# A change to a kernel

A Trainium2 kernel in raw Bass. Each change is traced through the code before it is run; then its result is given, and at the end why.

## The inputs

From the reference program:

~~~python
kernel_name = 'mk_vit_tower_cls_d1_tok_img768_r4_23d01a'
~~~

The reference program's inputs, by name, type and shape:

~~~text
x: float32 [64, 3, 112, 112]
cls_tok: float32 [1, 1, 192]
L0_tok_W: float32 [3840, 192]
L0_tok_b: float32 [192]
L0_tok_gamma: float32 [192]
L0_tok_beta: float32 [192]
L0_attn_Wq: float32 [192, 96]
L0_attn_Wk: float32 [192, 96]
L0_attn_Wv: float32 [192, 192]
L0_attn_Wgk1: float32 [192, 16]
L0_attn_Wgk2: float32 [16, 96]
L0_attn_bgk2: float32 [96]
L0_attn_Wg: float32 [192, 192]
L0_attn_o_norm_w: float32 [16]
L0_attn_Wo: float32 [192, 192]
L0_ffn_f_know: float32 [128, 192, 128]
L0_ffn_r_know: float32 [128, 128, 192]
L0_ffn_W_fk: float32 [192, 64]
L0_ffn_b_fk: float32 [64]
L0_ffn_W_rk: float32 [192, 64]
L0_ffn_b_rk: float32 [64]
L0_ffn_emb_fk: float32 [128, 64]
L0_ffn_emb_rk: float32 [128, 64]
~~~

## The kernel

This version passes the check below. Parts that the changes do not touch are left out, as marked.

~~~python
from contextlib import ExitStack
import numpy as np
import concourse.bass as bass
from concourse import mybir
from concourse.alu_op_type import AluOpType as ALU
ACT = mybir.ActivationFunctionType
F32, BF16 = mybir.dt.float32, mybir.dt.bfloat16
I32, U32, U16 = mybir.dt.int32, mybir.dt.uint32, mybir.dt.uint16
AX = mybir.AxisListType
EXP_LN_SET = 6
B, C, HW, PATCH = 64, 3, 112, 16
GRID = HW // PATCH
NPATCH = GRID * GRID
T = NPATCH + 1
D, KD, H = 192, 96, 12
HK, HV = KD // H, D // H
LR = 16
DH = D // 2
PAIRS = B // 2
ROWS = 2 * T
# ... lines 21 to 28 left out
NTOK = B * T
NTILE = NTOK // 128
NN, R, DS, TOPK = 128, 128, 64, 4
# ... lines 32 to 37 left out
def vit_kernel(nc, x, cls_tok, tok_W, tok_b, tok_gamma, tok_beta, Wq, Wk, Wv, Wgk1, Wgk2, bgk2, Wg,
# ... lines 39 to 45 left out
    with ExitStack() as top:
        def sbt(name, shape, dt=F32):
            return top.enter_context(nc.sbuf_tensor(name, shape, dt))
        know = sbt("know", [128, NN * 2 * R])
        ident = sbt("ident", [128, 128])
        mhalf = sbt("mhalf", [128, 32])
        psum = [top.enter_context(nc.psum_tensor(f"bank{i}", [128, 512], F32)) for i in range(8)]
        sems = {}
        def S(name):
            if name not in sems:
                sems[name] = top.enter_context(nc.semaphore(name))
            return sems[name]
        def hold(eng, name, value, who):
            eng.wait_ge(S(name), value)
            eng.sem_inc(S(f"passed_{who}"), 1)
        K = dict(nc=nc, S=S, hold=hold, know=know, ident=ident, mhalf=mhalf, psum=psum, h1_d=h1_d, xs_d=xs_d,
                 hp_d=hp_d, hs_d=hs_d, op_d=op_d, out_d=out_d)
        part1(K, x, cls_tok, tok_W, tok_b, tok_gamma, tok_beta, Wq, Wk, Wv, Wgk1, Wgk2, bgk2, Wg, o_norm_w, Wo,
              f_know)
        part2(K, f_know, r_know, W_fk, b_fk, W_rk, b_rk, emb_fk, emb_rk)
NCHUNK = (PAIRS - 2) // 2
KCH = 5
NMASK = 9
TAIL = NCHUNK * KCH
def part1(K, x, cls_tok, tok_W, tok_b, tok_gamma, tok_beta, Wq, Wk, Wv, Wgk1, Wgk2, bgk2, Wg, o_norm_w, Wo,
          f_know):
    nc, know, ident, mhalf, psum = (K[k] for k in ("nc", "know", "ident", "mhalf", "psum"))
    h1_d, xs_d, hs_d = K["h1_d"], K["xs_d"], K["hs_d"]
    with ExitStack() as ctx:
        def sb(name, shape, dt=F32):
            return ctx.enter_context(nc.sbuf_tensor(name, shape, dt))
        S, hold = K["S"], K["hold"]
        tail0 = TAIL * 2 * R
        h_res = know[:, tail0:tail0 + PAIRS * D].rearrange("p (i d) -> p i d", d=D)
        gate = know[0:DH, tail0 + PAIRS * D:tail0 + PAIRS * (D + 2 * ROWS)].rearrange("p (i k c) -> p i k c", k=2, c=ROWS)
        stage = know[:, 0:5 * HALF * D].rearrange("p (s v e) -> p s v e", s=5, v=HALF)
        zeros = sb("zeros", [128, 512])
        weff = sb("weff", [2 * KC, HALF, D])
        raw = sb("raw", [KC, 2, 2, GRID, XW])
        img = sb("img", [2 * KC, 2, 2, GRID, HW])
        wq = sb("wq", [DH, 2, KD]); wk = sb("wk", [DH, 2, KD])
        wgk = sb("wgk", [DH, 2, KD]); wgk1T = sb("wgk1T", [LR, 2, DH])
        wgk1 = sb("wgk1", [DH, 2, LR]); wgk2 = sb("wgk2", [LR, KD])
        wv = sb("wv", [DH, 2, D]); wg = sb("wg", [DH, 2, D]); wo = sb("wo", [DH, 2, D])
        onw = sb("onw", [DH, 1]); bgk = sb("bgk", [KD, 1])
        tokb = sb("tokb", [128, D]); gam = sb("gam", [128, D]); bet = sb("bet", [128, D])
        causal = sb("causal", [128, T])
        headm = sb("headm", [KD, H])
        carry = sb("carry", [KD, 2, T])
        s0 = sb("s0", [128, D]); st6 = sb("st6", [128, 2, 6]); mv = sb("mv", [128, 2, 2])
        rs0 = sb("rs0", [128, 1]); rs1 = sb("rs1", [128, 1]); ve = sb("ve", [128, 2])
        xn0 = sb("xn0", [128, D]); xg = sb("xg", [128, D]); xn = sb("xn", [ROWS, D])
        hnT = sb("hnT", [DH, 2, 2, 64])
        zz = sb("zz", [KD, ROWS]); mz = sb("mz", [KD, ROWS]); az = sb("az", [KD, ROWS]); ez = sb("ez", [KD, ROWS])
        lz = sb("lz", [KD, ROWS]); gl = sb("gl", [KD, 2, T]); gs = sb("gs", [KD, 2, T])
        dd = sb("dd", [KD, 2, T]); dc = sb("dc", [KD, 2, T]); eq = sb("eq", [KD, ROWS]); ek = sb("ek", [KD, ROWS])
        qt = sb("qt", [KD, 2, T]); kt = sb("kt", [KD, 2, 2, 64]); qx = sb("qx", [KD, 2, 2, H, T])
        vv = sb("vv", [128, 2, H, 2, HV]); att = sb("att", [128, 2, H, T])
        sq = sb("sq", [T, H * 2 * HV]); ms = sb("ms", [T, H * 2]); mse = sb("mse", [T, H * 2]); rso = sb("rso", [T, H * 2])
        on = sb("on", [T, 2, D]); eg = sb("eg", [DH, 2 * ROWS]); eg1 = sb("eg1", [DH, 2 * ROWS])
# ... lines 106 to 112 stand in the diff
                body(t, t % 2, lambda d, t=t: 0 <= t - d < N, t)
            with eng.Fori(0, (N - T0) // 2) as j:
                for u in range(2):
                    body(T0 + u + 2 * j, u, lambda d: True, T0)
            for t in range(N, N + DEPTH):
                body(t, t % 2, lambda d, t=t: 0 <= t - d < N, t)
        @block.sync
        def _(eng):
            eng.wait_ge(S("cleared"), 1)
            n = 0
            for s, (u0, v0) in enumerate(SH):
                for c in range(C):
                    wsrc = tok_W[(s * C + c) * PATCH * PATCH:(s * C + c + 1) * PATCH * PATCH, :].rearrange(
                        "(i j) e -> i j e", j=PATCH)
                    nlo = HALF - v0
                    p = c * WIN + u0
                    eng.dma_start(stage[p:p + PATCH, s, v0:HALF, :], wsrc[:, 0:nlo, :]).then_inc(S("w_in"), 16)
                    eng.dma_start(stage[KC + p:KC + p + PATCH, s, 0:PATCH - nlo, :],
                                  wsrc[:, nlo:PATCH, :]).then_inc(S("w_in"), 16)
                    n += 2
            assert n == 30
            xr = x.rearrange("b c (y u) w -> c u b y w", u=PATCH)
            def load_rows(i, u):
                for b in range(2):
                    src = xr[:, :, bass.ds(i * 2 + b, 1), :, :]
                    for c in range(C):
                        p = c * WIN
                        eng.dma_start(raw[p + 1:p + 17, u, b, :, 1:1 + HW], src[c, :, 0]).then_inc(S(f"rows{u}"), 16)
                    eng.dma_start(raw[0:KC:WIN, u, b, 1:GRID, 1:1 + HW],
                                  src[:, PATCH - 1, 0, 0:GRID - 1, :]).then_inc(S(f"rows{u}"), 16)
                    eng.dma_start(raw[WIN - 1:KC:WIN, u, b, 0:GRID - 1, 1:1 + HW],
                                  src[:, 0, 0, 1:GRID, :]).then_inc(S(f"rows{u}"), 16)
            def spread(i, u, first):
                hold(eng, f"rows{u}", 160 + (i // 2 * 160 if isinstance(i, int) else (i - u) * 80), "sp")
                if not first:
                    hold(eng, "tok", i - 1, "sp")
                for half in range(2):
                    n = HW if half == 0 else XW - HALF
                    eng.dma_start(img[half * KC:(half + 1) * KC, u, :, :, 0:n],
                                  raw[:, u, :, :, half * HALF:half * HALF + n]).then_inc(S(f"img{u}"), 16)
            eng.wait_ge(S("img_clear"), 2)
            load_rows(0, 0)
            load_rows(1, 1)
            spread(0, 0, True)
            spread(1, 1, True)
            eng.wait_ge(S("img0"), 32)
            load_rows(2, 0)
            eng.wait_ge(S("weff_done"), 1)
            eng.wait_ge(S("cst"), 9)
            def clear(dst, j, n=8):
                flat = dst.rearrange("(p r) d -> p (r d)", p=128)
                total = flat.shape[1]
                per = total // NCHUNK // 8 * 8
                m = per // n if n > 1 else total - NCHUNK * per
                eng.dma_start(flat[:, bass.ds(j * per, n * m)].rearrange("p (n m) -> p n m", n=n),
                              zeros[:, 0:m].unsqueeze(1).to_broadcast([128, n, m])).then_inc(S("zeroed"), 16)
            def chunk(j, last):
                for u in range(2):
                    i = 2 * j + 2 + u
                    if u == 0 or not last:
                        hold(eng, f"img{1 - u}", 16 * i + (16 if u else 0), "sp")
                        load_rows(i + 1, 1 - u)
                    spread(i, u, False)
                    if u == 0:
                        for half in range(2):
                            eng.dma_start(know[0:DH, bass.ds(j * (KCH * 2 * R), KCH * 2 * R)].rearrange(
                                              "p (n k r) -> p n k r", k=2, r=R)[:, :, half, :],
                                          f_know[bass.ds(j * KCH, KCH), half * DH:(half + 1) * DH, :].rearrange("n p r -> p n r")
# ... lines 181 to 189 left out
            eng.wait_ge(S("h1"), N)
            h1v = h1_d.rearrange("(i b t) d -> b t i d", b=2, t=T)
            for b in range(2):
                eng.dma_start(h1v[b, 1:T], h_res[b * NPATCH:(b + 1) * NPATCH, :, :]).then_inc(S("h1_out"), 16)
                eng.dma_start(h1v[b, 0:1], h_res[PROWS + b:PROWS + b + 1, :, :]).then_inc(S("h1_out"), 16)
# ... lines 195 to 198 left out
        def _(eng):
# ... lines 200 to 204 left out
            eng.memset(ident[:, :], 0.0).then_inc(S("cst"), 1)
# ... lines 206 to 208 left out
            eng.memset(kt[:, :, :, :], 0.0).then_inc(S("cst"), 1)
            eng.memset(vv[:, :, :, :, :], 0.0).then_inc(S("cst"), 1)
            eng.memset(hnT[:, :, :, :], 0.0).then_inc(S("cst"), 1)
# ... lines 212 to 220 left out
            masked(ident[:, :], ALU.not_equal, 1.0, 0, -1, 1)
            masked(headm[:, :], ALU.is_ge, 0.0, 0, -HK, 1)
            masked(headm[:, :], ALU.is_ge, 0.0, HK - 1, HK, -1)
# ... lines 224 to 229 left out
            eng.memset(carry[:, :, NPATCH:T], 0.0).then_inc(S("masks"), 1)
# ... lines 231 to 233 left out
            def tick(t, u, has, first):
# ... lines 235 to 237 left out
                if has(0):
# ... lines 239 to 241 left out
                    power(rs1[0:ROWS, :], ve[0:ROWS, 1:2], 1, "rs1")
                if has(1):
                    i = t - 1
                    eng.wait_ge(S("qt"), i + 1)
                    if first >= 3:
                        eng.wait_ge(S("scores"), i - 1)
                    for b in range(2):
                        eng.tensor_tensor(qx[:, 1 - u, b, :, :], qt[:, b, :].unsqueeze(1).to_broadcast([KD, H, T]),
                                          headm[:, :].unsqueeze(2).to_broadcast([KD, H, T]),
                                          ALU.mult).then_inc(S("qx"), 1)
            ticks(eng, tick)
        @block.scalar
        def _(eng):
# ... lines 255 to 259 left out
            eng.dma_start(h_res[PROWS:ROWS, :, :],
                          cls_tok.rearrange("a b d -> a (b d)").unsqueeze(1).to_broadcast([2, PAIRS, D])).then_inc(S("ld"), 16)
            for dst, src in ((wq, Wq), (wk, Wk), (wv, Wv), (wg, Wg), (wo, Wo), (wgk1, Wgk1)):
                eng.dma_start(dst[:, :, :], src.rearrange("(k p) n -> p k n", p=DH)).then_inc(S("ld"), 16)
            eng.dma_start(wgk2[:, :], Wgk2).then_inc(S("ld"), 16)
            eng.dma_start(bgk[:, :], bgk2.rearrange("(p o) -> p o", o=1)).then_inc(S("ld"), 16)
            for h in range(KD // HV):
                eng.dma_start(onw[h * HV:(h + 1) * HV, :], o_norm_w.rearrange("(p o) -> p o", o=1)).then_inc(S("ld"), 16)
            def tick(t, u, has, first):
                if has(1):
                    i = t - 1
                    eng.wait_ge(S("T1"), i + 1)
                    if first >= 2:
                        eng.wait_ge(S("proj"), i)
                    src = ps_T[0:DH, 0:2 * ROWS].rearrange("p (k c) -> p k c", k=2)
                    eng.activation(hnT[:, :, :, 0:NPATCH], src[:, :, 0:PROWS].rearrange("p k (b t) -> p k b t", b=2),
                                   ACT.Copy).then_inc(S("hnT"), 1)
                    eng.activation(hnT[:, :, :, NPATCH], src[:, :, PROWS:ROWS], ACT.Copy).then_inc(S("hnT"), 1)
                if has(1):
                    i = t - 1
                    gk = ps_qkg[0:KD, 2 * ROWS:3 * ROWS]
# ... lines 281 to 295 left out
                    eng.activation(eg[:, :], ps_vg[0:DH, D:D + 2 * ROWS], ACT.Exp, scale=-1.0).then_inc(S("eg"), 1)
# ... lines 297 to 302 left out
                if has(3):
# ... lines 304 to 307 left out
                    eng.activation(sq[:, :], ps_o[0:T, 0:2 * D], ACT.Square).then_inc(S("sq"), 1)
                if has(1):
                    i = t - 1
                    eng.wait_ge(S("dc"), i + 1)
                    if first >= 2:
                        eng.wait_ge(S("qt"), i)
                        eng.wait_ge(S("kt"), i)
                    flat = dc[:, :, :].rearrange("p b t -> p (b t)")
                    eng.activation(ek[:, :], flat, ACT.Exp, scale=-1.0 / GATE_DIV).then_inc(S("ek"), 1)
                    eng.activation(eq[:, :], flat, ACT.Exp, scale=1.0 / GATE_DIV).then_inc(S("eq"), 1)
            ticks(eng, tick)
        @block.vector
        def _(eng):
            eng.wait_ge(S("w_in"), 480)
            for n in range(4):
                a = stage[0:2 * KC, 0] if n == 0 else weff[:, :, :]
                if n:
                    eng.wait_ge(S("wsum"), n)
                eng.tensor_tensor(weff[:, :, :], a, stage[0:2 * KC, n + 1], ALU.add).then_inc(S("wsum"), 1)
            eng.wait_ge(S("wsum"), 4)
            eng.wait_ge(S("ld"), 16 * 18)
            eng.wait_ge(S("masks"), NMASK)
            eng.tensor_scalar(wo[:, :, :], wo[:, :, :], onw[:, 0:1], None, ALU.mult).then_inc(S("weff_done"), 1)
            eng.wait_ge(S("w1T"), 1)
            eng.tensor_copy(wgk1T[:, :, :], ps_T[0:LR, 0:D].rearrange("p (k c) -> p k c", k=2)).then_inc(S("w1Tc"), 1)
            eng.wait_ge(S("wgkps"), 1)
            eng.tensor_copy(wgk[:, :, :], ps_T[0:DH, 0:2 * KD].rearrange("p (k c) -> p k c", k=2)).then_inc(S("wgk"), 1)
            def norm_stats(src, rows, l, i):
                eng.bn_stats(st6[0:rows, l, :], src).then_inc(S(f"st{l}"), 1)
                hold(eng, f"st{l}", i + 1, "dve")
                eng.bn_aggr(mv[0:rows, l, :], st6[0:rows, l, :]).then_inc(S(f"mv{l}"), 1)
                eng.wait_ge(S(f"mv{l}"), i + 1)
                eng.tensor_scalar(ve[0:rows, l:l + 1], mv[0:rows, l, 1:2], EPS, None, ALU.add).then_inc(S(f"ve{l}"), 1)
            def tick(t, u, has, first):
                if has(0):
                    i = t
                    eng.wait_ge(S("tok"), i + 1)
                    eng.tensor_tensor(s0[0:PROWS, :], ps_tok[0:PROWS, 0:D], tokb[0:PROWS, :], ALU.add).then_inc(S("s0"), 1)
                    hold(eng, "s0", i + 1, "dve")
                    norm_stats(s0[0:PROWS, :], PROWS, 0, i)
                if has(4):
                    i = t - 4
                    eng.wait_ge(S("rso"), i + 1)
                    if first >= 5:
                        eng.wait_ge(S("T2"), i)
                    eng.tensor_tensor(on[:, :, :].rearrange("p b (h v) -> p h b v", h=H),
                                      ps_o[0:T, 0:2 * D].rearrange("p (h b v) -> p h b v", h=H, b=2),
                                      rso[:, :].rearrange("p (h b) -> p h b", h=H).unsqueeze(3).to_broadcast([T, H, 2, HV]),
                                      ALU.mult).then_inc(S("on"), 1)
                if has(0):
                    i = t
                    eng.wait_ge(S("rs0"), i + 1)
                    eng.tensor_scalar(xn0[0:PROWS, :], s0[0:PROWS, :], mv[0:PROWS, 0, 0:1], rs0[0:PROWS, 0:1],
                                      ALU.subtract, ALU.mult).then_inc(S("xn0"), 1)
                    eng.wait_ge(S("xn0"), i + 1)
                    eng.tensor_tensor(xg[0:PROWS, :], xn0[0:PROWS, :], gam[0:PROWS, :], ALU.mult).then_inc(S("xg"), 1)
                    eng.wait_ge(S("xg"), i + 1)
# ... lines 365 to 370 stand in the diff
                    eng.tensor_scalar(mz[:, :], zz[:, :], 0.0, None, ALU.min).then_inc(S("mz"), 1)
                    eng.wait_ge(S("mz"), i + 1)
                    eng.wait_ge(S("lz"), i + 1)
                    eng.tensor_tensor(gl[:, :, :].rearrange("p b t -> p (b t)"), mz[:, :], lz[:, :],
                                      ALU.subtract).then_inc(S("gl"), 1)
                    eng.wait_ge(S("gl"), i + 1)
                    eng.tensor_tensor(gl[:, :, 0:1], gl[:, :, 0:1], gl[:, :, NPATCH:T], ALU.add).then_inc(S("gl2"), 1)
                    eng.wait_ge(S("gl2"), i + 1)
                    eng.tensor_tensor_scan(gs[:, :, :].rearrange("p b t -> p (b t)"),
                                           carry[:, :, :].rearrange("p b t -> p (b t)"),
                                           gl[:, :, :].rearrange("p b t -> p (b t)"), 0.0, ALU.mult,
                                           ALU.add).then_inc(S("gs"), 1)
                    eng.wait_ge(S("gs"), i + 1)
                    eng.tensor_tensor(dd[:, :, :], gs[:, :, :], gs[:, :, T // 2 - 1:T // 2].to_broadcast([KD, 2, T]),
                                      ALU.subtract).then_inc(S("dd"), 1)
                    eng.wait_ge(S("dd"), i + 1)
                    if first >= 2:
                        eng.wait_ge(S("eq"), i)
                    eng.tensor_scalar(dc[:, :, :], dd[:, :, :], -CLAMP, CLAMP, ALU.max, ALU.min).then_inc(S("dc"), 1)
                if has(0):
                    i = t
                    eng.wait_ge(S("rs1"), i + 1)
                    if first >= 1:
# ... lines 394 to 399 stand in the diff
                    if first >= 6:
                        eng.wait_ge(S("wo"), i - 1)
                    src = ps_T[0:DH, 256:256 + 2 * ROWS].rearrange("p (k b t) -> p k b t", k=2, b=2)
                    gv = gate[:, bass.ds(i, 1), :, :].rearrange("p o k (b t) -> p (o k) b t", b=2)
                    dst = oT[:, u, :, :]
                    eng.tensor_tensor(dst[:, :, 0:PROWS].rearrange("p k (b t) -> p k b t", b=2), src[:, :, :, 0:NPATCH],
                                      gv[:, :, :, 0:NPATCH], ALU.mult).then_inc(S("oT"), 1)
                    eng.tensor_tensor(dst[:, :, PROWS:ROWS], src[:, :, :, NPATCH], gv[:, :, :, NPATCH],
                                      ALU.mult).then_inc(S("oT"), 1)
                if has(3):
                    i = t - 3
                    eng.wait_ge(S("sq"), i + 1)
                    eng.tensor_reduce(ms[:, :], sq[:, :].rearrange("p (g v) -> p g v", v=HV), AX.X,
                                      ALU.add).then_inc(S("ms"), 1)
                    eng.wait_ge(S("ms"), i + 1)
# ... lines 415 to 433 stand in the diff
                    eng.reciprocal(sg[:, :], eg1[:, :]).then_inc(S("sg"), 1)
                if has(1):
                    i = t - 1
                    eng.wait_ge(S("sg"), i + 1)
                    eng.wait_ge(S("vv"), 2 * i + 2)
                    eng.tensor_tensor(gate[:, bass.ds(i, 1), :, :].rearrange("p o k c -> p (o k) c"), ps_vg[0:DH, D:D + 2 * ROWS].rearrange("p (k c) -> p k c", k=2),
                                      sg[:, :].rearrange("p (k c) -> p k c", k=2), ALU.mult).then_inc(S("gate"), 1)
                if has(2):
                    i = t - 2
                    if first >= 4:
                        eng.wait_ge(S("pv"), i - 1)
                    eng.wait_ge(S("scores"), i + 1)
                    for n, bank in enumerate((ps_sa, ps_sb)):
                        eng.tensor_tensor(att[:, u, 6 * n:6 * n + 6, :],
# ... lines 448 to 458 stand in the diff
            eng.wait_ge(S("weff_done"), 1)
            for k in range(2):
                last = eng.transpose(ps_T[0:LR, k * DH:(k + 1) * DH], wgk1[:, k, :], ident[0:DH, 0:DH])
            last.then_inc(S("w1T"), 1)
            eng.wait_ge(S("w1Tc"), 1)
            for k in range(2):
                last = eng.matmul(ps_T[0:DH, k * KD:(k + 1) * KD], wgk1T[:, k, :], wgk2[:, :], start=True, stop=True)
            last.then_inc(S("wgkps"), 1)
# ... lines 467 to 481 stand in the diff
                    if first >= 1:
                        eng.wait_ge(S("s0"), i)
                    for v in range(HALF):
# ... lines 485 to 490 stand in the diff
                    if first >= 2:
                        eng.wait_ge(S("qt"), i)
                        eng.wait_ge(S("kt"), i)
                    for slot, w in ((2, wgk), (1, wk), (0, wq)):
                        for k in range(2):
                            last = eng.matmul(ps_qkg[0:KD, slot * ROWS:(slot + 1) * ROWS], w[:, k, :], hnT[:, k, :, 0:T],
                                              start=(k == 0), stop=(k == 1))
                    last.then_inc(S("gkps"), 1)
                    if first >= 2:
                        eng.wait_ge(S("gate"), i)
                        eng.wait_ge(S("vv"), 2 * i)
                    for m in range(2):
                        for k in range(2):
                            eng.matmul(ps_vg[0:DH, D + m * ROWS:D + (m + 1) * ROWS], wg[:, k, m * DH:(m + 1) * DH],
                                       hnT[:, k, :, 0:T], start=(k == 0), stop=(k == 1))
                    for k in range(2):
                        last = eng.matmul(ps_vg[:, 0:D], hnT[:, k, :, :], wv[:, k, :], start=(k == 0), stop=(k == 1))
                    last.then_inc(S("proj"), 1)
                if has(3):
                    i = t - 3
                    eng.wait_ge(S("att"), 2 * i + 2)
                    eng.wait_ge(S("vv"), 2 * i + 2)
                    if first >= 4:
                        eng.wait_ge(S("on"), i)
                    for h in range(H):
                        last = eng.matmul(ps_o[0:T, h * 2 * HV:(h + 1) * 2 * HV], att[:, 1 - u, h, :],
                                          vv[:, 1 - u, h, :, :], start=True, stop=True)
                    last.then_inc(S("pv"), 1)
                if has(4):
                    i = t - 4
                    hold(eng, "on", i + 1, "pe")
                    if first >= 5:
                        hold(eng, "oT", 2 * i, "pe")
                    for b in range(2):
                        for k in range(2):
                            c = 256 + k * ROWS + b * T
                            last = eng.transpose(ps_T[0:DH, c:c + T], on[:, b, k * DH:(k + 1) * DH], ident[0:T, 0:T])
                    last.then_inc(S("T2"), 1)
                if has(2):
                    i = t - 2
                    eng.wait_ge(S("qx"), 2 * i + 2)
                    eng.wait_ge(S("kt"), i + 1)
                    if first >= 3:
                        eng.wait_ge(S("att"), 2 * i)
                    for b in range(2):
                        for n, bank in enumerate((ps_sa, ps_sb)):
# ... lines 537 to 550 stand in the diff
    h1_d, out_d = K["h1_d"], K["out_d"]
    sorted_in = (K["xs_d"], K["hs_d"])
    sorted_out = (K["hp_d"], K["op_d"])
    width_in, width_out = (D, R), (R, D)
    NT4 = NG * GQ
    HT = NT4 // 2
    IDX, EXPS, ZS, REC = 0, 8, 16, 18
    with ExitStack() as ctx:
        def sb(name, shape, dt=F32):
            return ctx.enter_context(nc.sbuf_tensor(name, shape, dt))
        h1c = sb("h1c", [128, NTILE, D]); hn2 = sb("hn2", [128, NTILE, D])
        rank = sb("rank", [128, NTILE, 2 * NN], U16)
        rec = sb("rec", [128, REC]); recs = sb("recs", [128, NTILE, REC])
        wcat = sb("wcat", [DH, 2, 2 * DS]); bcat = sb("bcat", [2 * DS, 1])
        emb = sb("emb", [128, 2, 2 * DS]); embT = sb("embT", [2 * DS, 2, NN])
        esq = sb("esq", [128, DS]); ess = sb("ess", [128, 2]); enr = sb("enr", [128, 2]); einv = sb("einv", [128, 2])
        phalf = sb("phalf", [128, 2])
        colI = sb("colI", [128, NN], I32); col = sb("col", [128, NN]); colb = sb("colb", [128, NN], BF16)
        rowI = sb("rowI", [128, 2], I32); row = sb("row", [128, 2])
        before = sb("before", [128, 128], BF16)
        upto = sb("upto", [128, 128], BF16)
        onesf = sb("onesf", [128, NN])
        st6 = sb("st6b", [128, 6]); mv = sb("mvb", [128, 2]); ve = sb("veb", [128, 1]); rs = sb("rsb", [128, 1])
        xn2 = sb("xn2", [128, D]); hT2 = sb("hT2", [DH, 2, 128]); qT = sb("qT", [2 * DS, 128])
        lg = sb("lg", [128, 2, NN]); m8 = sb("m8", [128, 2, 8]); i8 = sb("i8", [128, 2, 8], U32)
        negm = sb("negm", [128, 2]); junk = sb("junk", [128, NN])
        oh = sb("oh", [128, TOPK, 2, NN], BF16)
        se = sb("se", [128, NTILE, 2]); zs = sb("zs", [128, NTILE, 2]); rw = sb("rw", [128, NTILE, 2])
        wts = sb("wts", [128, NTILE, 2, TOPK])
        cI = sb("cI", [128, 2, NN], I32); cS = sb("cS", [128, 2, NN], I32); ntl = sb("ntl", [128, 2, NN])
        incl = sb("incl", [128, 2, NN]); off0 = sb("off0", [128, 2, NN]); off = sb("off", [128, 2, NN])
        eidc = sb("eidc", [128, 2, 2]); eid = sb("eid", [1, 2, NT4], I32)
        ro = sb("ro", [128, NN]); pj = sb("pj", [128, NN]); posf = sb("posf", [128, TOPK])
        posI = sb("posI", [128, 2, 2, TOPK], I32); pos_all = sb("pos_all", [128, NTILE, 2, TOPK], I32)
        gposI = sb("gposI", [128, 2, TOPK], I32)
        rows_out = sb("rows_out", [128, 2, D])
        pjs = sb("pjs", [128, TOPK, NN])
        block = ctx.enter_context(nc.Block())
        N, T0 = NTILE, 5
        def ticks(eng, body, depth, n=N, t0=T0):
            for t in range(t0):
                body(t, t % 2, lambda d, t=t: 0 <= t - d < n, t)
            with eng.Fori(0, (n - t0) // 2) as j:
                for u in range(2):
                    body(t0 + u + 2 * j, (t0 + u) % 2, lambda d: True, t0)
            for t in range(n, n + depth):
                body(t, t % 2, lambda d, t=t: 0 <= t - d < n, t)
        G0 = 4
        free = hn2[:, :, :].rearrange("p n d -> p (n d)")
        spare = lambda n: free[:, n * 2 * GQ * D:(n + 1) * 2 * GQ * D].rearrange("p (u q d) -> p u q d", u=2, d=D)
        xg, eo, got = spare(0), spare(1), spare(2)
        free1 = h1c[:, :, :].rearrange("p n d -> p (n d)")
        xT = free1[:, 0:2 * GQ * 256].rearrange("p (u c) -> p u c", u=2)
        at = 2 * GQ * 256
        acc = free1[:, at:at + TOPK * D].rearrange("p (j d) -> p j d", d=D)
        at += TOPK * D
        resid = free1[:, at:at + 2 * D].rearrange("p (u d) -> p u d", d=D)
# ... lines 608 to 614 left out
        def _(eng):
            eng.dma_start(h1c[:, :, :], h1_d.rearrange("(n p) d -> p n d", p=128)).then_inc(S("h1c"), 16)
            for half in range(2):
                eng.dma_start(know[0:DH, TAIL * 2 * R:].rearrange("p (n k r) -> p n k r", k=2, r=R)[:, :, half, :],
                              f_know[TAIL:NN, half * DH:(half + 1) * DH, :].rearrange("n p r -> p n r")
# ... lines 620 to 622 left out
            for r in range(2):
                for u in range(2):
                    eng.wait_ge(S(f"scat{r}{u}"), 64 * ((N + 1 - u) // 2))
                def tick(t, u, has, first, r=r):
                    if has(0):
                        if first >= 2:
                            hold(eng, f"xTp{r}", t - 1, "sp")
                        eng.dma_start(xg_of(r, u), group_rows(sorted_in[r], t)).then_inc(S(f"rows_in{r}{u}"), 16)
                    if has(2):
                        g = t - 2
                        hold(eng, f"eoA{r}", g + 1, "sp")
                        hold(eng, f"eoV{r}", g + 1, "sp")
# ... lines 635 to 642 left out
            def tick(t, u, has, first):
                if has(0):
                    if first >= 2:
                        hold(eng, "y", t - 1, "sp")
                    eng.dma_start(resid[:, u, :], h1_d[bass.ds(t * 128, 128), :]).then_inc(S(f"resid{u}"), 16)
                if has(1):
                    i = t - 1
                    hold(eng, "y", i + 1, "sp")
                    eng.dma_start(out_d[bass.ds(i * 128, 128), :], rows_out[:, 1 - u, :]).then_inc(S(f"out{1 - u}"), 16)
            ticks(eng, tick, 1)
            for u in range(2):
                eng.wait_ge(S(f"out{u}"), 16 * ((N + 1 - u) // 2))
        @block.gpsimd
        def _(eng):
# ... lines 657 to 678 left out
            def scatter(r, u, n_pos, n_rows, row_sem, dram, width):
                hold(eng, f"pos{r}", n_pos, "pool")
                hold(eng, row_sem, n_rows, "pool")
# ... lines 682 to 696 left out
            def tick(t, u, has, first):
                if has(0):
                    hold(eng, "gpos", t + 1, "pool")
                    if first >= 2:
                        hold(eng, "mix", 4 * (t - 1), "pool")
# ... lines 702 to 707 left out
            def tick(t, u, has, first):
                if has(0):
                    hold(eng, "gpos", N + t + 1, "pool")
                    if first >= 2:
                        hold(eng, "y", t - 1, "pool")
# ... lines 713 to 715 left out
        def _(eng):
            eng.wait_ge(S("emb0"), 1)
            for r, (W, bias, e) in enumerate(((W_fk, b_fk, emb_fk), (W_rk, b_rk, emb_rk))):
                cols = slice(r * DS, (r + 1) * DS)
                eng.dma_start(wcat[:, :, cols], W.rearrange("(k p) n -> p k n", p=DH)).then_inc(S("ld2"), 16)
# ... lines 721 to 731 left out
            def tick(t, u, has, first):
# ... lines 733 to 743 left out
                if has(0):
# ... lines 745 to 747 left out
                    eng.activation(hT2[:, :, :], psum[2][0:DH, 0:256].rearrange("p (k c) -> p k c", k=2),
# ... lines 749 to 775 left out
            for r in range(2):
                def tick(t, u, has, first, r=r):
                    if has(0):
# ... lines 779 to 781 left out
                        eng.activation(xT[0:DH if r == 0 else 128, u, 0:512 if r == 0 else 256],
                                       psum[0][0:DH if r == 0 else 128, 0:512 if r == 0 else 256],
# ... lines 784 to 794 left out
        def _(eng):
# ... lines 796 to 800 left out
            eng.tensor_scalar(einv[:, :], enr[:, :], 1e-8, None, ALU.add).then_inc(S("einv"), 1)
# ... lines 802 to 804 left out
            for r in range(2):
                eng.tensor_scalar(emb[:, r, :], emb[:, r, :], enr[:, r:r + 1], None, ALU.mult).then_inc(S("embn"), 1)
            eng.wait_ge(S("cst3"), 3)
            eng.wait_ge(S("h1c"), 16)
            def tick(t, u, has, first):
                if has(0):
                    eng.bn_stats(st6[:, :], h1c[:, t, :]).then_inc(S("stb"), 1)
                    hold(eng, "stb", t + 1, "dve")
                    eng.bn_aggr(mv[:, :], st6[:, :]).then_inc(S("mvb"), 1)
                    eng.wait_ge(S("mvb"), t + 1)
                    eng.tensor_scalar(ve[:, :], mv[:, 1:2], EPS, None, ALU.add).then_inc(S("veb"), 1)
                if has(1):
                    i = t - 1
                    hold(eng, "lg", i + 1, "dve")
                    if first >= 2:
                        hold(eng, "e4", 2 * i, "dve")
# ... lines 821 to 823 left out
                    eng.tensor_scalar(negm[:, :], m8[:, :, 0], -1.0, None, ALU.mult).then_inc(S("negm"), 1)
# ... lines 825 to 831 left out
                if has(0):
# ... lines 833 to 836 left out
                    eng.tensor_scalar(xn2[:, :], h1c[:, t, :], mv[:, 0:1], rs[:, 0:1], ALU.subtract,
                                      ALU.mult).then_inc(S("xn2"), 1)
# ... lines 839 to 850 left out
            eng.wait_ge(S("recs"), N)
            e_all = recs[:, :, EXPS:EXPS + 8].rearrange("p n (r j) -> p n r j", r=2)
            eng.tensor_reduce(se[:, :, :], e_all, AX.X, ALU.add).then_inc(S("w"), 1)
            eng.wait_ge(S("w"), 1)
            eng.scalar_tensor_tensor(out=zs[:, :, :], in0=recs[:, :, ZS:REC], scalar=1e-8, in1=se[:, :, :],
                                     op0=ALU.mult, op1=ALU.add).then_inc(S("w"), 1)
# ... lines 857 to 859 left out
            for r in range(2):
                eng.tensor_tensor(wts[:, :, r, :], e_all[:, :, r, :],
                                  rw[:, :, r:r + 1].to_broadcast([128, N, TOPK]), ALU.mult).then_inc(S("w"), 1)
            eng.wait_ge(S("ranku"), N)
            eng.wait_ge(S("rank"), N)
            eng.tensor_scalar(cI[:, :, :], psum[0][:, 0:2 * NN].rearrange("p (r n) -> p r n", r=2), 127.0, None,
                              ALU.add).then_inc(S("ord"), 1)
# ... lines 867 to 871 left out
            for r in range(2):
                eng.tensor_tensor_scan(incl[:, r, :], onesf[:, :], ntl[:, r, :], 0.0, ALU.mult,
                                       ALU.add).then_inc(S("ord"), 1)
# ... lines 875 to 877 left out
            eng.tensor_scalar(off[:, :, :], off0[:, :, :], 128.0, None, ALU.mult).then_inc(S("ord"), 1)
            n = 7
            for r in range(2):
                for hh in range(2):
                    eng.wait_ge(S("ord"), n)
                    eng.scalar_tensor_tensor(out=pj[0:HT, :], in0=incl[0:HT, r, :], scalar=row[0:HT, hh:hh + 1],
                                             in1=onesf[0:HT, :], op0=ALU.is_le, op1=ALU.mult,
# ... lines 885 to 888 left out
            eng.tensor_scalar(eid[:, :, :], psum[1][0:1, 0:2 * NT4].rearrange("p (r n) -> p r n", r=2),
                              float(NN - 1), None, ALU.min).then_inc(S("ordered"), 1)
            eng.wait_ge(S("w"), 5)
            def positions(r, i, u, i_done):
                eng.wait_ge(S("ro"), N * r + i_done) if i_done is not None or r else None
                eng.tensor_tensor(ro[:, :], rank[:, i, r * NN:(r + 1) * NN], off[:, r, :], ALU.add).then_inc(S("ro"), 1)
                eng.wait_ge(S("ro"), N * r + i + 1)
                for j in range(TOPK):
                    eng.scalar_tensor_tensor(out=pjs[:, j, :], in0=col[:, :],
                                             scalar=recs[:, i, IDX + 4 * r + j:IDX + 4 * r + j + 1], in1=ro[:, :],
                                             op0=ALU.is_equal, op1=ALU.mult,
                                             accum_out=posf[:, j:j + 1]).then_inc(S("pj"), 1)
                eng.wait_ge(S("pj"), 4 * (N * r + i + 1))
# ... lines 902 to 909 left out
            def expert(r):
                def tick(t, u, has, first):
                    if has(0):
# ... lines 913 to 915 left out
                        if r == 0:
                            eng.tensor_copy(xT[0:DH, u, 512:1024], psum[1][0:DH, :]).then_inc(S("xTV0"), 1)
# ... lines 918 to 929 left out
            for u in range(2):
                eng.wait_ge(S(f"scat0{u}"), 64 * ((N + 1 - u) // 2))
            eng.wait_ge(S("pall"), N)
            def tick(t, u, has, first):
# ... lines 934 to 940 left out
                if has(1):
                    i, v = t - 1, 1 - u
                    eng.wait_ge(S(f"gath{v}"), 64 * (i // 2) + 64 if isinstance(i, int) else (i - v) * 32 + 64)
                    for j in range(TOPK):
                        w = wts[:, i, 0, j:j + 1]
                        if j == 0:
                            eng.tensor_scalar(acc[:, 0, 0:R], got[:, v, 0, 0:R], w, None, ALU.mult).then_inc(S("mix"), 1)
                        else:
                            eng.wait_ge(S("mix"), 4 * i + j)
                            dst = rows_out[:, v, 0:R] if j == TOPK - 1 else acc[:, j, 0:R]
                            eng.scalar_tensor_tensor(out=dst, in0=got[:, v, j, 0:R], scalar=w, in1=acc[:, j - 1, 0:R],
                                                     op0=ALU.mult, op1=ALU.add).then_inc(S("mix"), 1)
            ticks(eng, tick, 1)
            expert(1)
            for u in range(2):
                eng.wait_ge(S(f"scat1{u}"), 64 * ((N + 1 - u) // 2))
            eng.wait_ge(S("pall"), 2 * N)
            def tick(t, u, has, first):
# ... lines 959 to 962 left out
                if has(1):
# ... lines 964 to 968 left out
                    for j in range(TOPK):
# ... lines 970 to 973 left out
                        ins = eng.scalar_tensor_tensor(out=dst, in0=got[:, v, j, :], scalar=wts[:, i, 1, j:j + 1],
                                                       in1=src, op0=ALU.mult, op1=ALU.add)
# ... lines 976 to 980 left out
        def _(eng):
            eng.wait_ge(S("embn"), 2)
            for r in range(2):
                last = eng.transpose(psum[4][:, r * NN:(r + 1) * NN], emb[:, r, :], ident[:, :])
            last.then_inc(S("embTp"), 1)
            eng.wait_ge(S("embT"), 1)
            eng.wait_ge(S("ld2"), 96)
            def tick(t, u, has, first):
                if has(2):
                    i = t - 2
                    eng.wait_ge(S("oh"), 8 * i + 8)
                    for j in range(TOPK):
                        last = eng.matmul(psum[0][:, 0:2 * NN], before[:, :], oh[:, j, :, :],
                                          start=(first == 2 and j == 0), stop=False, skip_group_check=True)
                    last.then_inc(S("rankp"), 1)
                    eng.wait_ge(S("rank"), i + 1)
                    for j in range(TOPK):
                        last = eng.matmul(psum[0][:, 0:2 * NN], upto[:, :], oh[:, j, :, :],
                                          start=False, stop=False, skip_group_check=True)
                    last.then_inc(S("ranku"), 1)
# ... lines 1001 to 1006 left out
                if has(0):
                    hold(eng, "xn2", t + 1, "pe")
                    if first >= 1:
                        hold(eng, "hT2", t, "pe")
                    for k in range(2):
                        last = eng.transpose(psum[2][0:DH, k * 128:(k + 1) * 128], xn2[:, k * DH:(k + 1) * DH], ident[:, :])
                    last.then_inc(S("T3"), 1)
# ... lines 1014 to 1016 left out
                    for k in range(2):
                        last = eng.matmul(psum[3][:, 0:128], wcat[:, k, :], hT2[:, k, :], start=(k == 0), stop=(k == 1))
                    last.then_inc(S("qp"), 1)
            ticks(eng, tick, 2)
            eng.wait_ge(S("ord"), 11)
            for r in range(2):
                for hh in range(2):
                    at = r * NT4 + hh * HT
                    last = eng.matmul(psum[1][0:1, at:at + HT], eidc[0:HT, r, hh:hh + 1], ident[0:HT, 0:HT],
                                      start=True, stop=True)
            last.then_inc(S("eidp"), 1)
            eng.wait_ge(S("ordered"), 1)
            for r in range(2):
# ... lines 1030 to 1033 left out
                kd = DH if r == 0 else 128
                nk = 2 if r == 0 else 1
                wo = width_out[r]
                regs = [eng.alloc_register(f"neuron{r}{q}") for q in range(GQ)]
                def tick(t, u, has, first, r=r, kd=kd, nk=nk, wo=wo, regs=regs):
                    if has(0):
                        hold(eng, f"rows_in{r}{u}", 16 * (t // 2) + 16 if isinstance(t, int) else (t - u) * 8 + 16, "pe")
                        if first >= 1:
                            hold(eng, f"xTA{r}", t, "pe")
                            hold(eng, f"xTV{r}", t, "pe")
                        for q in range(GQ):
                            for k in range(nk):
                                at = (q % 2) * nk * 128 + k * 128
                                last = eng.transpose(psum[q // 2][0:kd, at:at + 128],
                                                     xg_of(r, u)[:, q, k * kd:(k + 1) * kd], ident[:, :])
                        last.then_inc(S(f"xTp{r}"), 1)
                    if has(1):
# ... lines 1051 to 1057 left out
                        for q in range(GQ):
                            for k in range(nk):
                                at = (q * nk + k) * 128
                                last = eng.matmul(psum[2 + 2 * v + q // 2][:, (q % 2) * wo:(q % 2 + 1) * wo],
                                                  xT[0:kd, v, at:at + 128],
                                                  know[0:kd, bass.ds(vals[q] * (nk * wo) + k * wo, wo)],
                                                  start=(k == 0), stop=(k == nk - 1))
                        last.then_inc(S(f"prod{r}"), 1)
# ... lines 1066 to 1070 left out
_OUTS = [((B, T, D), "float32")]
# ... lines 1072 to 1089 left out
~~~

## The check

Each version is built for the chip and then run in the instruction-level simulator with its race detector on. The run must end, and the outputs must be finite and agree with the reference within bounds. A version can fail by a data race, a semaphore race, a deadlock, NaN or inf, wrong values, a read of memory that it has not written, or a refusal by the build. The simulator fills memory that was never written with NaN and refuses most reads of bytes that still belong to an earlier tile.

## Change 1, to the kernel above

~~~diff
--- before.py
+++ after.py
@@ -106,7 +106,7 @@
         sg = sb("sg", [DH, 2 * ROWS]); oT = sb("oT", [DH, 2, 2, ROWS])
         ps_tok, ps_T, ps_qkg, ps_vg, ps_sa, ps_sb, ps_o, ps_wo = psum
         block = ctx.enter_context(nc.Block())
-        N, DEPTH = PAIRS, 4
+        N, DEPTH = PAIRS, 5
         T0 = 6
         def ticks(eng, body):
             for t in range(T0):
@@ -365,6 +365,11 @@
                     eng.tensor_tensor(h_res[0:PROWS, i, :], xg[0:PROWS, :], bet[0:PROWS, :], ALU.add).then_inc(S("h0"), 1)
                     hold(eng, "h0", i + 1, "dve")
                     norm_stats(h_res[0:ROWS, i, :], ROWS, 1, i)
+                if has(5):
+                    i = t - 5
+                    eng.wait_ge(S("wo"), i + 1)
+                    eng.tensor_tensor(h_res[0:ROWS, i, :], h_res[0:ROWS, i, :], ps_wo[0:ROWS, 0:D],
+                                      ALU.add).then_inc(S("h1"), 1)
                 if has(1):
                     i = t - 1
                     eng.wait_ge(S("zz"), i + 1)
@@ -394,6 +399,19 @@
                         eng.wait_ge(S("T1"), i)
                     eng.tensor_scalar(xn[:, :], h_res[0:ROWS, i, :], mv[0:ROWS, 1, 0:1], rs1[0:ROWS, 0:1],
                                       ALU.subtract, ALU.mult).then_inc(S("xn"), 1)
+                if has(1):
+                    i = t - 1
+                    eng.wait_ge(S("ek"), i + 1)
+                    if first >= 3:
+                        eng.wait_ge(S("scores"), i - 1)
+                    eng.tensor_tensor(kt[:, 1 - u, :, 0:T], ps_qkg[0:KD, ROWS:2 * ROWS].rearrange("p (b t) -> p b t", b=2),
+                                      ek[:, :].rearrange("p (b t) -> p b t", b=2), ALU.mult).then_inc(S("kt"), 1)
+                    eng.wait_ge(S("eq"), i + 1)
+                    if first >= 2:
+                        eng.wait_ge(S("qx"), 2 * i)
+                    eng.scalar_tensor_tensor(out=qt[:, :, :], in0=ps_qkg[0:KD, 0:ROWS].rearrange("p (b t) -> p b t", b=2),
+                                             scalar=float(HK) ** -0.5, in1=eq[:, :].rearrange("p (b t) -> p b t", b=2),
+                                             op0=ALU.mult, op1=ALU.mult).then_inc(S("qt"), 1)
                 if has(4):
                     i = t - 4
                     eng.wait_ge(S("T2"), i + 1)
@@ -415,19 +433,6 @@
                     eng.tensor_scalar(mse[:, :], ms[:, :], 1.0 / HV, EPS, ALU.mult, ALU.add).then_inc(S("mse"), 1)
                 if has(1):
                     i = t - 1
-                    eng.wait_ge(S("ek"), i + 1)
-                    if first >= 3:
-                        eng.wait_ge(S("scores"), i - 1)
-                    eng.tensor_tensor(kt[:, 1 - u, :, 0:T], ps_qkg[0:KD, ROWS:2 * ROWS].rearrange("p (b t) -> p b t", b=2),
-                                      ek[:, :].rearrange("p (b t) -> p b t", b=2), ALU.mult).then_inc(S("kt"), 1)
-                    eng.wait_ge(S("eq"), i + 1)
-                    if first >= 2:
-                        eng.wait_ge(S("qx"), 2 * i)
-                    eng.scalar_tensor_tensor(out=qt[:, :, :], in0=ps_qkg[0:KD, 0:ROWS].rearrange("p (b t) -> p b t", b=2),
-                                             scalar=float(HK) ** -0.5, in1=eq[:, :].rearrange("p (b t) -> p b t", b=2),
-                                             op0=ALU.mult, op1=ALU.mult).then_inc(S("qt"), 1)
-                if has(1):
-                    i = t - 1
                     eng.wait_ge(S("eg"), i + 1)
                     eng.tensor_scalar(eg1[:, :], eg[:, :], 1.0, None, ALU.add).then_inc(S("eg1"), 1)
                     eng.wait_ge(S("eg1"), i + 1)
@@ -448,11 +453,6 @@
                                           bank[:, 0:300].rearrange("p (h t) -> p h t", h=6),
                                           causal[:, :].unsqueeze(1).to_broadcast([128, 6, T]),
                                           ALU.mult).then_inc(S("att"), 1)
-                if has(4):
-                    i = t - 4
-                    eng.wait_ge(S("wo"), i + 1)
-                    eng.tensor_tensor(h_res[0:ROWS, i, :], h_res[0:ROWS, i, :], ps_wo[0:ROWS, 0:D],
-                                      ALU.add).then_inc(S("h1"), 1)
             ticks(eng, tick)
         @block.tensor
         def _(eng):
@@ -467,15 +467,6 @@
             eng.wait_ge(S("wgk"), 1)
             eng.wait_ge(S("img_clear"), 2)
             def tick(t, u, has, first):
-                if has(1):
-                    i = t - 1
-                    eng.wait_ge(S("xn"), i + 1)
-                    if first >= 2:
-                        eng.wait_ge(S("hnT"), 2 * i)
-                    for k in range(2):
-                        last = eng.transpose(ps_T[0:DH, k * ROWS:(k + 1) * ROWS], xn[:, k * DH:(k + 1) * DH],
-                                             ident[0:ROWS, 0:ROWS])
-                    last.then_inc(S("T1"), 1)
                 if has(0):
                     i = t
                     eng.wait_ge(S(f"img{u}"), 16 * (i - u) + 32)
@@ -485,6 +476,25 @@
                         lhs = img[:, u, :, :, :].rearrange("p b y w -> p (b y w)")[:, v:v + PATCH * (PROWS - 1) + 1:PATCH]
                         last = eng.matmul(ps_tok[0:PROWS, 0:D], lhs, weff[:, v, :], start=(v == 0), stop=(v == HALF - 1))
                     last.then_inc(S("tok"), 1)
+                if has(1):
+                    i = t - 1
+                    if first >= 5:
+                        hold(eng, "oT", 2 * (i - 3), "pe")
+                    eng.wait_ge(S("xn"), i + 1)
+                    if first >= 2:
+                        eng.wait_ge(S("hnT"), 2 * i)
+                    for k in range(2):
+                        last = eng.transpose(ps_T[0:DH, k * ROWS:(k + 1) * ROWS], xn[:, k * DH:(k + 1) * DH],
+                                             ident[0:ROWS, 0:ROWS])
+                    last.then_inc(S("T1"), 1)
+                if has(5):
+                    i = t - 5
+                    eng.wait_ge(S("oT"), 2 * i + 2)
+                    if first >= 6:
+                        eng.wait_ge(S("h1"), i)
+                    for k in range(2):
+                        last = eng.matmul(ps_wo[0:ROWS, 0:D], oT[:, 1 - u, k, :], wo[:, k, :], start=(k == 0), stop=(k == 1))
+                    last.then_inc(S("wo"), 1)
                 if has(1):
                     i = t - 1
                     eng.wait_ge(S("hnT"), 2 * i + 2)
@@ -537,14 +547,6 @@
                             last = eng.matmul(bank[64 * b:64 * b + 64, 0:300], kt[:, u, b, :],
                                               qx[:, u, b, 6 * n:6 * n + 6, :], start=True, stop=True)
                     last.then_inc(S("scores"), 1)
-                if has(4):
-                    i = t - 4
-                    eng.wait_ge(S("oT"), 2 * i + 2)
-                    if first >= 5:
-                        eng.wait_ge(S("h1"), i)
-                    for k in range(2):
-                        last = eng.matmul(ps_wo[0:ROWS, 0:D], oT[:, u, k, :], wo[:, k, :], start=(k == 0), stop=(k == 1))
-                    last.then_inc(S("wo"), 1)
             ticks(eng, tick)
 def part2(K, f_know, r_know, W_fk, b_fk, W_rk, b_rk, emb_fk, emb_rk):
     nc, S, hold, know, ident, mhalf, psum = (K[k] for k in ("nc", "S", "hold", "know", "ident", "mhalf", "psum"))
~~~

### Trace

1. The hunks in diff order.
   - `DEPTH` goes 4→5.
   - DVE: the `h1` add moves from `has(4)` at the tick's end to `has(5)` after `norm_stats` (h_res, ps_wo, sems wo/h1).
   - DVE: the `kt`/`qt` block moves ahead of the `oT` block (ps_qkg, ek, eq, kt, qt).
   - PE: T1 moves behind tok and gains `hold(eng, "oT", 2 * (i - 3), "pe")` (ps_T).
   - PE: the `wo` matmul moves from the end of `has(4)` to `has(5)` between T1 and the projections, reading `oT[:, 1 - u, ...]`, with its guard now `first >= 6`.

2. Trip counts. N=32 and T0=6. The prologue runs t=0..5, the loop runs 13 trips of two (t=6..31), and the epilogue now runs t=32..36. In the loop every `has` is true; t=6 gives pair 1 for `has(5)`, so no index is negative. Pair 0 runs at t=5, and pairs 27..31 run at t=32..36. That makes 32 `wo` and 32 `h1` increments, which meets sync's `eng.wait_ge(S("h1"), N)`.

3. Does `oT` use the right slot? It is written at t=i+4 in slot u=i%2. It is read at t=i+5, where u is the other parity, so `1 - u` = i%2. At t=5, u=1 and slot 0 is read for pair 0. At t=36, u=0 and slot 1 is read for pair 31. The slots agree.

4. Is slot reuse of `oT` guarded at one tick more of lifetime? DVE keeps `if first >= 6: wait_ge(S("wo"), i - 1)`. At t=6, i=2 rewrites slot 0 and waits wo>=1, so pair 0's matmul is complete. At t=20, i=16 waits 15, covering pair 14. At t=35, i=31 waits 30, covering pair 29. At t=4 and t=5 the slots are fresh. Closed by that wait. The read side is closed by `wait_ge(S("oT"), 2 * i + 2)`.

5. ps_wo: PE writes pair i after `h1 >= i` from t=6, where i=1 waits 1. At t=5 there is no earlier reader. DVE reads after `wo >= i+1`. Both directions are ordered, so there is no bank conflict there. The add has one PSUM input and one SBUF input, both starting at partition 0, as the operand rules allow.

6. ps_T holds T1 at columns 0..199 and T2 at 256..455 of one bank. The Trainium skill's PSUM page says PE writes and DVE reads of one bank and quadrant collide even at disjoint columns. Suspicion: with `wo` no longer at the tick's end, PE can reach T1 of tick t while DVE still reads T2's output of tick t-1.
   - T2 at tick t-1 is for pair t-5.
   - The new hold in T1 is `2 * (i - 3)` with i=t-1, that is 2(t-4), covering pairs 0..t-5.
   - t=5: value 2, pair 0 finished. t=6: 4. t=20: 32. t=32: 56, pair 27 finished.
   - t=4 has no earlier T2, so `first >= 5` starts correctly.

   The hold sits before the transposes, so the reads are finished. Closed.

7. The other ps_T pairs. T2 at tick t against ACT's hnT copies: the projections of the same tick wait `hnT >= 2*i+2` before T2 is issued, and in t=33..35 all hnT copies are already waited on. T2 against the previous oT read keeps its own `hold(eng, "oT", 2 * i, "pe")`. T1 against the previous hnT copies keeps `hnT >= 2*i`. ACT's hnT read follows T1, which follows the oT reads, so ACT and DVE do not read that bank together. The setup copies in ps_T are ended by `wait_ge(S("wgk"), 1)`.

8. kt/qt move. The ps_qkg reads follow `ek`, which follows `dc`, which follows the `zz` chain that began from gkps, the increment on the last of the three projections. The next PE write waits qt>=i and kt>=i at tick t+1. The kt slot reuse keeps `scores >= i-1`: at t=6, i=5 waits 4, covering pair 3 in the same slot. qt reuse keeps `qx >= 2*i`. All the waits travelled with the block.

9. Can the earlier kt/qt wait form a cycle? On ACT, `ek` of pair t-1 follows sq of pair t-3, which consumes ps_o written by pv. PE pv at tick t needs att of pair t-3 (DVE tick t-1), vv, and `on >= i`, that is pair t-4's `on`, which DVE does earlier in tick t. It needs no DVE work behind kt. Lines 304 to 307 are left out, so sq's exact waits are not visible; ACT, where they sit, is unaltered. Before the change kt also preceded `gate` and `att`; it now only precedes oT and ms as well. PE's T2 needs only `on` and the previous oT, and pv needs neither the current oT nor ms.

10. Can the new `h1` position form a cycle? DVE at tick t stops for `wo` of pair t-5. PE at tick t has tok(t), T1(t-1) and wo(t-5) in front.
    - tok waits img and s0 of pair t-1.
    - T1 waits oT of pair t-5 and xn of pair t-1, both from DVE tick t-1, and hnT of pair t-2 from ACT.
    - wo waits oT of pair t-5 and h1 of pair t-6, also from tick t-1.

    None needs DVE work of tick t behind `h1`. PE must finish tick t-1, ending with scores(t-3), which needs qx, kt and att of earlier DVE work, plus gpsimd. Closed.

11. Can tok ahead of T1 stall? Sync's `spread` waits `tok >= i-1`, so pair t's image needs only tokens through t-2; tok no longer waits behind T1, which is looser. DVE's xn(t) waits T1 of pair t-1, which PE reaches before DVE's xn. Closed.

12. h_res: pair i's stats and xn were read at tick i, five ticks ahead of the add on the same engine. The h0 write was waited on by `hold(eng, "h0", i + 1, "dve")`. xn's increment is waited on by T1, and hnT, proj and later steps lead to `wo`, so the old reads are complete before the overwrite. Sync reads h_res only after h1=32.

13. Semaphores. The increments of oT, wo and h1 each come from one engine in order, and their totals stay 64, 32 and 32. The added hold also increments passed_pe; no printed line waits on it. Gpsimd and ACT gain one empty tick at t=36, where none of their shown `has` tests hold. Lines 235 to 237 are left out; a gpsimd stage with depth up to 4 is empty there.

14. Weighing: no fault was found. The riskiest new access is T1's write into the ps_T bank beside DVE's oT read, and it is closed by `hold(eng, "oT", 2 * (i - 3), "pe")` with the exact count at t=5, 6 and 32. Second is the oT slot reuse, closed by `wo >= i - 1`. The forecast is that the check passes; the remaining doubt lies in the left-out lines.

Verdict before the run: it passes the check (chance of passing: 90 in 100).

### Result

The version passed the check.

## Why change 1 passed

A near version failed with a data race:

~~~text
PsumBankConflict: PSUM bank conflict (core 0): DVE READ(bank1) and the earlier PE WRITE(bank1) both use PSUM bank 1, partitions 0-31, and nothing orders them: the earlier instruction is PE instruction #156 and engine DVE is only synchronized with PE instructions through #141.
Prior Instruction I-1641 :  PE Matmult out=[dt.float32@bank1_set+100:[[512, 96], [1, 100]]] in=[dt.float32@ident_set:[[128, 100], [1, 100]], dt.float32@xn_set+96:[[192, 100], [1, 96]]] start_tensor_calc=True stop_tensor_calc=True is_transpose=True tile_size=(128, 128) tile_position=(0, 0)  update:S[T1]++1
[cut]
~~~

From that version to this one:

~~~diff
--- before.py
+++ after.py
@@ -479,4 +479,6 @@
                 if has(1):
                     i = t - 1
+                    if first >= 5:
+                        hold(eng, "oT", 2 * (i - 3), "pe")
                     eng.wait_ge(S("xn"), i + 1)
                     if first >= 2:
~~~

It passes because every access that the reordering moved still has a wait in front of it. The bank `ps_T` was the easiest to break. T1 writes its columns 0 to 199, while DVE's `oT` block reads columns 256 to 455 of the same bank. The old order put the `wo` matmul, with `eng.wait_ge(S("oT"), 2 * i + 2)`, at the end of PE's tick, so the next T1 came after those reads. Now that matmul follows T1, and `xn` is produced before the `oT` block in DVE's tick, so waiting on `xn` does not cover the reads. `hold(eng, "oT", 2 * (i - 3), "pe")` does: at t=5 it asks for 2 (pair 0), at t=32 for 56 (pairs 0 to 27).

The near version differs only by that hold. Its message names a T1 transpose writing bank 1 (reads `xn_set`, updates `T1`) and an unordered DVE read of bank 1. The message's cut part does not print the read, but it is the `oT` block's: no other DVE instruction in the ticks reads that bank, and PE starts its ticks only after the setup copies, at `eng.wait_ge(S("wgk"), 1)`.

The deciding rule, that columns do not separate two engines in one bank and quadrant, is in the Trainium skill's PSUM page, and the message applies it. The near version on a chip: not run.

The trace in hindsight. The forecast was right. Step 6 decided it: it named the T1 write against the previous tick's `oT` reads, and recounted the hold as 2, 4, 32 and 56 at t=5, 6, 20 and 32, all of which agree with the code. Step 8 rests on a left-out line for the order of `zz` after `gkps`. Step 9 rests on left-out ACT lines and says so. Step 13 assumes that no deeper stage hides in left-out gpsimd lines. The result settles the doubt about deadlock and those hidden waits for the simulator; it settles nothing about the chip.

To carry over. When a matmul is moved later in an engine's tick, check which other instructions relied on the wait in front of it, and recount that guard for every writer of the same PSUM bank, even at disjoint columns.
